# Moving the packed-weight half selection into, and the nibble unpacking within, the vector engine's expert-FFN stage

A Trainium2 kernel in raw Bass, reviewed for correctness before it was run.

## The reference

~~~python
import numpy as np
import jax
import jax.numpy as jnp
def _softmax(x, axis=-1):
    return jax.nn.softmax(x, axis=axis)
def _gelu(x):
    return jax.nn.gelu(x, approximate=True)
def _silu(x):
    return jax.nn.silu(x)
def _sigmoid(x):
    return jax.nn.sigmoid(x)
def _layernorm(x, axis=-1, eps=1e-05):
    m = jnp.mean(x, axis=axis, keepdims=True)
    v = jnp.var(x, axis=axis, keepdims=True)
    return (x - m) / jnp.sqrt(v + eps)
def _scatter_add(tgt, idx, src, axis=0):
    return tgt.at[idx].add(src)
def _segment_sum(src, seg, n):
    return jax.ops.segment_sum(src, seg, n)
kernel_name = 'mk_adaln_ffn_d2_seqx_r8_b57a33'
def setup_inputs(seed: int=0):
    np.random.seed(seed)
    _w = jnp.asarray
    def _rec_inputs():
        import jax
        import jax.numpy as jnp
        _rk = jax.random.key(seed)
        x = -0.000125 + 0.9999 * jax.random.normal(jax.random.fold_in(_rk, 1), (128, 32, 512), jnp.float32)
        _lenS = 32 - jax.random.randint(jax.random.fold_in(_rk, 7), (128,), 0, max(1, 32 // 4) + 1, jnp.int32)
        _lenS2 = 32 - jax.random.randint(jax.random.fold_in(_rk, 8), (128,), 0, max(1, 32 // 4) + 1, jnp.int32)
        cond_128 = 0.0061147 + 1.02565 * jax.random.normal(jax.random.fold_in(_rk, 11), (128, 128), jnp.float32)
        fside_S_0 = -0.022604 + 0.987366 * jax.random.normal(jax.random.fold_in(_rk, 12), (32,), jnp.float32)
        return (x, cond_128, fside_S_0)
    x, cond_128, fside_S_0 = _rec_inputs()
    def _L0_cond_setup():
        import jax, jax.numpy as jnp
        import numpy as np
        from jax import lax
        N, C_IN, L = (32, 32, 512)
        C_OUT, K, GROUPS = (32, 9, 4)
        C_DIM, PAD, STRIDE = (128, 4, 1)
        key = jax.random.key(seed)
        k1, k2, k3, k4, k5 = jax.random.split(key, 5)
        x = jax.random.normal(k1, (N, C_IN, L), dtype=jnp.float32)
        c = jax.random.normal(k2, (N, C_DIM), dtype=jnp.float32)
        weight = jax.random.normal(k3, (C_OUT, C_IN // GROUPS, K), dtype=jnp.float32)
        c_weight = jax.random.normal(k4, (C_OUT, C_DIM), dtype=jnp.float32)
        bias = jax.random.normal(k5, (C_OUT,), dtype=jnp.float32)
        return {'x': x, 'c': c, 'weight': weight, 'c_weight': c_weight, 'bias': bias}
    _L0_cond_all = _L0_cond_setup()
    _L0_cond_in = {k: v for k, v in _L0_cond_all.items() if k in ('weight', 'c_weight')}
    del _L0_cond_all
    def _L0_ffn_setup():
        import jax, jax.numpy as jnp
        import numpy as np
        TOP_K = 2
        key = jax.random.key(seed)
        k0, k1, k2 = jax.random.split(key, 3)
        B, S, D, H, E = (4, 256, 512, 512, 8)
        sc = 1.0 / np.sqrt(D).astype(np.float32)
        x = jax.random.normal(k0, (B, S, D), dtype=jnp.float32)
        W_gate = jax.random.normal(k1, (D, E), dtype=jnp.float32) * sc
        b_gate = jnp.zeros((E,), dtype=jnp.float32)
        W_e = jax.random.normal(k2, (E, D, H), dtype=jnp.float32) * sc
        b_e = jnp.zeros((E, H), dtype=jnp.float32)
        return {'x': x, 'W_gate': W_gate, 'b_gate': b_gate, 'W_e': W_e, 'b_e': b_e}
    _L0_ffn_all = _L0_ffn_setup()
    _L0_ffn_in = {k: v for k, v in _L0_ffn_all.items() if k in ('W_gate', 'b_gate', 'W_e', 'b_e')}
    del _L0_ffn_all
    def _L1_cond_setup():
        import jax, jax.numpy as jnp
        import numpy as np
        K = 8
        T = 1.0
        D_EMBD = 128
        IN_C = 32
        OUT_C = 32
        BS = 32
        H = 512
        HID = 128
        key = jax.random.key(seed)
        ks = jax.random.split(key, 10)
        s = lambda fan_in: 1.0 / np.sqrt(fan_in)
        return {'x': jax.random.normal(ks[0], (BS, IN_C, H), dtype=jnp.float32), 'embedding': jax.random.normal(ks[1], (BS, D_EMBD), dtype=jnp.float32), 'W0': jax.random.normal(ks[2], (D_EMBD, HID), dtype=jnp.float32) * s(D_EMBD), 'b0': jnp.zeros((HID,), dtype=jnp.float32), 'W1': jax.random.normal(ks[3], (HID, HID), dtype=jnp.float32) * s(HID), 'b1': jnp.zeros((HID,), dtype=jnp.float32), 'W2': jax.random.normal(ks[4], (HID, K), dtype=jnp.float32) * s(HID), 'b2': jnp.zeros((K,), dtype=jnp.float32), 'weight': jax.random.normal(ks[5], (K, OUT_C, IN_C, 1), dtype=jnp.float32) * s(IN_C), 'bias_k': jax.random.normal(ks[6], (K, OUT_C), dtype=jnp.float32) * 0.1}
    _L1_cond_all = _L1_cond_setup()
    _L1_cond_in = {k: v for k, v in _L1_cond_all.items() if k in ('W0', 'b0', 'W1', 'b1', 'W2', 'b2', 'weight', 'bias_k')}
    del _L1_cond_all
    def _L1_ffn_setup():
        import jax, jax.numpy as jnp
        import numpy as np
        B, S, IN, OUT = (4, 256, 512, 512)
        PACK = 8
        def _dequant(qweight, scales, zeros):
            qw = jax.lax.bitcast_convert_type(qweight, jnp.uint32)
            shifts = jnp.arange(PACK, dtype=jnp.uint32) * jnp.uint32(4)
            nib = qw[:, None, :] >> shifts[None, :, None] & jnp.uint32(15)
            q = nib.reshape(-1, qw.shape[1]).astype(jnp.float32)
            return scales[:, 0][None, :] * q - zeros[:, 0][None, :]
        key = jax.random.key(seed)
        k1, k2, k3, k4, k5 = jax.random.split(key, 5)
        x = jax.random.normal(k1, (B, S, IN), dtype=jnp.float32)
        qweight = jax.random.randint(k2, (IN // PACK, OUT), 0, 2147483647, dtype=jnp.int32)
        scales = jax.random.uniform(k3, (OUT, 1), dtype=jnp.float32, minval=0.005, maxval=0.02)
        zeros = jax.random.uniform(k4, (OUT, 1), dtype=jnp.float32, minval=0.0, maxval=0.15)
        bias = jax.random.normal(k5, (OUT,), dtype=jnp.float32) * 0.02
        return {'x': x, 'qweight': qweight, 'scales': scales, 'zeros': zeros, 'bias': bias}
    _L1_ffn_all = _L1_ffn_setup()
    _L1_ffn_in = {k: v for k, v in _L1_ffn_all.items() if k in ('qweight', 'scales', 'zeros', 'bias')}
    del _L1_ffn_all
    return {'x': x, 'cond_128': cond_128, 'fside_S_0': fside_S_0, 'L0_cond_weight': _L0_cond_in['weight'], 'L0_cond_c_weight': _L0_cond_in['c_weight'], 'L0_ffn_W_gate': _L0_ffn_in['W_gate'], 'L0_ffn_b_gate': _L0_ffn_in['b_gate'], 'L0_ffn_W_e': _L0_ffn_in['W_e'], 'L0_ffn_b_e': _L0_ffn_in['b_e'], 'L1_cond_W0': _L1_cond_in['W0'], 'L1_cond_b0': _L1_cond_in['b0'], 'L1_cond_W1': _L1_cond_in['W1'], 'L1_cond_b1': _L1_cond_in['b1'], 'L1_cond_W2': _L1_cond_in['W2'], 'L1_cond_b2': _L1_cond_in['b2'], 'L1_cond_weight': _L1_cond_in['weight'], 'L1_cond_bias_k': _L1_cond_in['bias_k'], 'L1_ffn_qweight': _L1_ffn_in['qweight'], 'L1_ffn_scales': _L1_ffn_in['scales'], 'L1_ffn_zeros': _L1_ffn_in['zeros'], 'L1_ffn_bias': _L1_ffn_in['bias']}
def reference(x, cond_128, fside_S_0, L0_cond_weight, L0_cond_c_weight, L0_ffn_W_gate, L0_ffn_b_gate, L0_ffn_W_e, L0_ffn_b_e, L1_cond_W0, L1_cond_b0, L1_cond_W1, L1_cond_b1, L1_cond_W2, L1_cond_b2, L1_cond_weight, L1_cond_bias_k, L1_ffn_qweight, L1_ffn_scales, L1_ffn_zeros, L1_ffn_bias):
    import jax
    import jax.numpy as jnp
    def _L0_cond_ref(x, c, weight, c_weight, bias):
        import jax, jax.numpy as jnp
        import numpy as np
        from jax import lax
        N, C_IN, L = (32, 32, 512)
        C_OUT, K, GROUPS = (32, 9, 4)
        C_DIM, PAD, STRIDE = (128, 4, 1)
        out = lax.conv_general_dilated(x, weight, window_strides=(STRIDE,), padding=[(PAD, PAD)], dimension_numbers=('NCH', 'OIH', 'NCH'), feature_group_count=GROUPS)
        ctx = jnp.einsum('nd,od->no', c, c_weight)
        out = out + ctx[:, :, None] + bias[None, :, None]
        return out
    def _L0_ffn_ref(x, W_gate, b_gate, W_e, b_e):
        import jax, jax.numpy as jnp
        import numpy as np
        TOP_K = 2
        logits = x @ W_gate + b_gate
        _, top_idx = jax.lax.top_k(logits, TOP_K)
        y_all = jax.nn.relu(jnp.einsum('bsd,edh->bseh', x, W_e) + b_e)
        y = jnp.take_along_axis(y_all, top_idx[..., None], axis=2)
        return y.mean(axis=2)
    def _L1_cond_ref(x, embedding, W0, b0, W1, b1, W2, b2, weight, bias_k):
        import jax, jax.numpy as jnp
        import numpy as np
        K = 8
        T = 1.0
        D_EMBD = 128
        IN_C = 32
        OUT_C = 32
        BS = 32
        H = 512
        HID = 128
        h = jax.nn.gelu(embedding @ W0 + b0, approximate=False)
        h = jax.nn.gelu(h @ W1 + b1, approximate=False)
        att = jax.nn.softmax((h @ W2 + b2) / T, axis=-1)
        agg_w = jnp.einsum('bk,koi->boi', att, weight[..., 0])
        agg_b = att @ bias_k
        out = jnp.einsum('boi,bih->boh', agg_w, x) + agg_b[:, :, None]
        return out
    def _L1_ffn_ref(x, qweight, scales, zeros, bias):
        import jax, jax.numpy as jnp
        import numpy as np
        B, S, IN, OUT = (4, 256, 512, 512)
        PACK = 8
        def _dequant(qweight, scales, zeros):
            qw = jax.lax.bitcast_convert_type(qweight, jnp.uint32)
            shifts = jnp.arange(PACK, dtype=jnp.uint32) * jnp.uint32(4)
            nib = qw[:, None, :] >> shifts[None, :, None] & jnp.uint32(15)
            q = nib.reshape(-1, qw.shape[1]).astype(jnp.float32)
            return scales[:, 0][None, :] * q - zeros[:, 0][None, :]
        W = _dequant(qweight, scales, zeros)
        out = jnp.einsum('bsi,io->bso', x, W) + bias
        return out
    x = x + _L0_ffn_ref(_L0_cond_ref(x, cond_128, L0_cond_weight, L0_cond_c_weight, fside_S_0), L0_ffn_W_gate, L0_ffn_b_gate, L0_ffn_W_e, L0_ffn_b_e)
    x = x + _L1_ffn_ref(_L1_cond_ref(x, cond_128, L1_cond_W0, L1_cond_b0, L1_cond_W1, L1_cond_b1, L1_cond_W2, L1_cond_b2, L1_cond_weight, L1_cond_bias_k), L1_ffn_qweight, L1_ffn_scales, L1_ffn_zeros, L1_ffn_bias)
    return x
_drawn_inputs = setup_inputs
def setup_inputs(seed=0):
    import zlib
    import numpy as np
    out = dict(_drawn_inputs(seed))
    spreads = {'L0_ffn_b_gate': (0.0, 2.0),
     'L0_ffn_b_e': (0.0, 2.0),
     'L1_cond_b0': (0.0, 0.1),
     'L1_cond_b1': (0.0, 0.1),
     'L1_cond_b2': (0.0, 0.1)}
    factors = {'L1_cond_bias_k': 2.823, 'L1_ffn_bias': 64.0}
    for name, (base, spread) in spreads.items():
        noise = np.random.default_rng([zlib.crc32(name.encode()), seed]).standard_normal(out[name].shape)
        drawn = base * np.exp(spread * noise) if base else spread * noise
        out[name] = jnp.asarray(drawn.astype(out[name].dtype))
    for name, factor in factors.items():
        out[name] = (out[name] * factor).astype(out[name].dtype)
    return out
~~~

## The kernel before

This version passed the check below.

Parts that the change does not touch are left out, as marked.

~~~python
from contextlib import ExitStack
import numpy as np
import concourse.bass as bass
from concourse import mybir
F32 = mybir.dt.float32
BF16 = mybir.dt.bfloat16
F32R = mybir.dt.float32r
I32 = mybir.dt.int32
U32 = mybir.dt.uint32
ALU = mybir.AluOpType
ACT = mybir.ActivationFunctionType
AX = mybir.AxisListType
P = 128
N, C, L = 128, 32, 512
SUB = P // C
NG = N // SUB
TAPS, PAD, CG = 9, 4, 8
PH = L // P
B = 32
MH = P // B
SHIFTS = 3
KW = TAPS + 2 * (PH - 1)
E = 8
REGION = P + N * C
NT = (2 * N * C - E) // P + E
U = 4
XR = 4
RK = 2 * B
# ... lines 29 to 45 left out
def build_program(nc, x, cond, fside, conv_w, ctx_w, w_gate, b_gate, w_e, b_e,
                  w0, b0, w1, b1, w2, b2, mix_w, mix_b, qweight, scales, zeros, bias, out):
    ctx = ExitStack()
    with ctx:
        def sb(name, shape, dt=F32):
            return ctx.enter_context(nc.sbuf_tensor(name, shape, dt))
        def sem(name):
            return ctx.enter_context(nc.semaphore(name))
        def dram(name, shape):
            return nc.dram_tensor(name, shape, F32, kind="Internal").ap()
# ... lines 56 to 162 left out
        bank = [ctx.enter_context(nc.psum_tensor(f"bank{i}", [P, 512], F32)) for i in range(8)]
# ... lines 164 to 252 left out
        N_CONSTS = 12
        WARM_START, WARM = 8, 34
        N_NIBBLES = 7 + 4 * 2
        N_DEQ = N_NIBBLES + 3 + 3 + 3 + 9
        CTX_FIRST = 2 * P
# ... lines 258 to 392 left out
            act.wait_ge(ident_ready, 2)
            act.copy(g0[:, 0:1], ident[:, 0:1])
            act.wait_ge(convw_in, 16 * (C // CG))
            pick_taps(act.copy, range(PH // 2, PH), act_taps)
            def step1(g, j):
                a = g + 1
                if live(a, NG):
                    wait(act, ph_done, a + 1)
                    wait(act, conv_done, a - 1)
                    act.copy(phases[:, (j + 1) % 2, :, 1:P + 1].rearrange("k s (h l) -> k h s l", h=MH),
                             ps_ph[:, :].rearrange("k (h s l) -> k h s l", h=MH, s=SUB)).then_inc(ph_ready, 1)
                a = g - 1
                if live(a, NG):
                    ja = (j - 1) % U
                    wait(act, tok_done, a + 1)
                    wait(act, scattered[ja], (a - ja) * (32 // U))
                    act.copy(htok[:, ja, :].rearrange("t (h p l) -> t p h l", h=MH, p=PH),
                             ps_tok[:, :].rearrange("t (p h l) -> t p h l", p=PH, h=MH)).then_inc(tok_ready, 1)
                if isinstance(g, int) and g == -1:
                    act.dma_start(bg_bc[:, :], b_gate.rearrange("(a e) -> a e", a=1).to_broadcast((P, E))).then_inc(bg_in, 16)
                    for u in range(2):
                        act.dma_start(words[u:P:2, :], qweight).then_inc(q_in, 16)
                    act.dma_start(scale_bc[:, :], scales.rearrange("n a -> a n").to_broadcast((P, L))).then_inc(q_in, 16)
                    act.dma_start(zero_bc[:, :], zeros.rearrange("n a -> a n").to_broadcast((P, L))).then_inc(q_in, 16)
                    act.dma_start(bias_bc[:, :], bias.rearrange("(a n) -> a n", a=1).to_broadcast((P, L))).then_inc(q_in, 16)
                if isinstance(g, int) and g == lo1 - 1:
                    act.dma_start(be_bc[:, :, :].rearrange("p e n -> p (e n)"),
                                  b_e.rearrange("(a e) n -> a (e n)", a=1).to_broadcast((P, E * L))).then_inc(be_in, 16)
                if isinstance(g, int) and g >= hi1:
                    if g == hi1:
                        act.wait_ge(mlp_in, 16 * 8)
                        act.wait_ge(mlp_mm, 1)
                        act.activation(g0[:, :], ps_misc[:, 0:N], ACT.Gelu, bias=b0_sb[:, 0:1]).then_inc(mlp_ev, 1)
                    if g == hi1 + 1:
                        act.wait_ge(mlp_mm, 2)
                        act.activation(g1[:, :], ps_misc[:, 0:N], ACT.Gelu, bias=b1_sb[:, 0:1]).then_inc(mlp_ev, 1)
                    if g == hi1 + 3:
                        act.wait_ge(mlp_ev, 5)
                        act.activation(att_x[:, :], att[:, :], ACT.Exp, accum_out=att_s[:, 0:1]).then_inc(mlp_ev, 1)
            act.wait_ge(pads_ready, 2)
            stepped(act, step1, -1, lo1, hi1, NG + 1)
            act.wait_ge(lT_ready, 1)
            act.wait_ge(mlp_ev, 11)
            act.dma_start(mixb_d, mixb_sb[:, :]).then_inc(mix_out, 16)
            act.dma_start(mix_d, mix_sb[:, :, :]).then_inc(mix_out, 16)
            def step2(s, j):
                a = s
                if live(a, NT):
                    wait(act, sum_ready, a + 1)
                    wait(act, result_out[j % 2], (a - j % 2) * 8)
                    act.activation(ring_b[:, j % 2, :], ring_a[:, j % 2, :], ACT.Relu, scale=0.5).then_inc(result_ready, 1)
                    wait(act, result_ready, a + 1)
                    act.dma_start(result_d[bass.ds(a * P, P), :], ring_b[:, j % 2, :]).then_inc(result_out[j % 2], 16)
            step2(0, 0)
            act.wait_ge(mixbd_zero, 1)
            act.wait_ge(mix_out, 32)
            act.wait_ge(mixb_one, 1)
            act.dma_start(mixb_row[0:1, :], mixb_d.rearrange("(a n) c -> a (n c)", a=1)).then_inc(mix_in, 16)
            for s in range(SUB):
                rows = slice(s * C, (s + 1) * C)
                act.dma_start(mix_bd[rows, :, rows],
                              mix_d.rearrange("(g s) i o -> s i g o", s=SUB)[s]).then_inc(mix_in, 16)
            stepped(act, step2, 1, lo2, hi2, NT)
            def step3(g, j):
                if live(g, NG):
                    wait(act, terms_done, g + 1)
                    wait(act, low_done, g - 1)
                    act.copy(terms_t[:, j % 2, :], ps_terms[j % 2][0:RK, 0:P]).then_inc(thigh_ready, 1)
                a = g + 1
                if live(a, NG):
                    ja = (j + 1) % 2
                    wait(act, mixed_done, a + 1)
                    wait(act, lin_done, a - 1)
                    act.copy(high[:, ja, :], ps_mix[ja][:, :]).then_inc(high_ready, 1)
                a = g + 2
                if live(a, NG):
                    ja = (j + 2) % 2
                    wait(act, y_ready, a + 1)
                    wait(act, terms_done, a - 1)
                    act.activation(ysum_cols[:, ja, :], is_sum[:, :], ACT.Copy, scale=ysum[:, ja:ja + 1]).then_inc(ysum_ready, 1)
                a = g + 5
                if live(a, NG):
                    ja = (j + 5) % U
                    wait(act, gathered[ja], (a - ja) * (32 // U))
                    act.copy(gidx[:, ja, :], place_i[:, bass.ds(a, 1), :].rearrange("p a k -> p (a k)")).then_inc(gidx_ready, 1)
            act.wait_ge(place_ready, 1)
            stepped(act, step3, -5, lo3, hi3 - U, NG)
        @block.vector
        def _(dve):
            def transpose_x(a, ja):
                wait(dve, x_in[ja], ring_count(a, ja, XR))
                wait(dve, ph_done, a - 1)
                dve.transpose(ring_a[:, ja % 2, :].rearrange("m (h q i) -> m q h i", h=MH, q=PH),
                              xt[:, ja, :].rearrange("c (h l q) -> c q h l", h=MH, q=PH)).then_inc(xT_ready, 1)
            dve.memset(wfull[:, :, :], 0.0).then_inc(wfull_zero, 1)
            dve.wait_ge(condT_done, 2)
            dve.tensor_copy(condT[:, :], ps_misc[:, 0:N]).then_inc(condT_ready, 1)
            dve.tensor_copy(cwT[:, :], ps_misc[:, N:N + C]).then_inc(condT_ready, 1)
            dve.wait_ge(ctx_mm, 1)
            dve.wait_ge(fs_in, 16)
            dve.tensor_tensor(ctx_sb[:, :], ps_misc[:, 0:C], fs_bc[:, :], ALU.add).then_inc(ctx_ready, 1)
            dve.wait_ge(convw_in, 16 * (C // CG))
            pick_taps(dve.tensor_copy, range(PH // 2), dve_taps)
            transpose_x(0, 0)
            for t in range(SHIFTS):
                dve.wait_ge(wT_done, t + 1)
                dve.tensor_copy(wconv[:, t, :, :].rearrange("k p o -> k (p o)"), ps_w[t][:, 0:P]).then_inc(wconv_ready, 1)
            deqs = [0]
            def deq_step(ins):
                deqs[0] += 1
                ins.then_inc(deq, 1)
                dve.wait_ge(deq, deqs[0])
            def pick_halves():
                half = orow[:, 1, :].bitcast(I32)
                odd_part = htok[:, 0, :]
                deq_step(dve.tensor_scalar(odd_i[:, :], lane_i[:, :], 1, None, ALU.bitwise_and))
                deq_step(dve.tensor_copy(odd[:, :], odd_i[:, :]))
                deq_step(dve.tensor_scalar(even[:, :], odd[:, :], -1.0, 1.0, ALU.mult, ALU.add))
                dve.wait_ge(q_in, 16 * 5)
                deq_step(dve.tensor_scalar(half, words[:, :], 16, None, ALU.logical_shift_right))
                deq_step(dve.tensor_scalar(odd_part, half, odd[:, 0:1], None, ALU.mult))
                deq_step(dve.tensor_scalar(half, words[:, :], 65535, None, ALU.bitwise_and))
                deq_step(dve.scalar_tensor_tensor(words[:, :], half, even[:, 0:1], odd_part, ALU.mult, ALU.add))
            def nibbles(j):
                nibble = orow[:, 1, :].bitcast(I32)
                deq_step(dve.tensor_scalar(nibble, words[:, :], 4 * j, 15, ALU.logical_shift_right, ALU.bitwise_and))
                deq_step(dve.tensor_copy(wq[:, j, :], nibble))
            def rank_masks():
                deq_step(dve.tensor_scalar(is_sum[:, :], cls[:, :], 0.0, None, ALU.is_equal))
                deq_step(dve.tensor_scalar(sel_b[:, :], cls[0:2, :], lane[0:2, 0:1], 1.0, ALU.subtract, ALU.is_equal))
                deq_step(dve.tensor_scalar(ones_r[:, :], cls[:, 0:RK], 0.0, 1.0, ALU.mult, ALU.add))
                deq_step(dve.tensor_scalar(cls_i[:, :], lane_i[:, :], B - 1, None, ALU.bitwise_and))
                deq_step(dve.tensor_scalar(cls_i[:, :], cls_i[:, :], 1, None, ALU.logical_shift_right))
                deq_step(dve.tensor_copy(cls_p[:, :], cls_i[:, :]))
                deq_step(dve.tensor_scalar(term[:, 0:1], cls_p[:, :], 0.0, -1.0, ALU.is_equal, ALU.mult))
                for k in range(1, 3):
                    deq_step(dve.tensor_scalar(term[:, k:k + 1], cls_p[:, :], float(k), None, ALU.is_equal))
            full = words[0:RK, :].bitcast(F32)
            full_high = orow[0:RK, 1, :]
            full_low = orow[0:RK, 0, :]
            def rank_sums():
                dve.wait_ge(colsum_done, 1)
                deq_step(dve.tensor_tensor(full, ps_low[0][0:RK, :], scale_bc[0:RK, :], ALU.mult))
                deq_step(dve.scalar_tensor_tensor(full, zero_bc[0:RK, :], float(-L), full, ALU.mult, ALU.add))
                deq_step(dve.tensor_scalar(full, full, term[0:RK, 1:2], None, ALU.mult))
            def rank_rows():
                deq_step(dve.scalar_tensor_tensor(full, zero_bc[0:RK, :], term[0:RK, 0:1], full, ALU.mult, ALU.add))
                deq_step(dve.scalar_tensor_tensor(full, bias_bc[0:RK, :], term[0:RK, 2:3], full, ALU.mult, ALU.add))
                deq_step(dve.tensor_copy(full_high.bitcast(F32R), full))
            def rank_split():
                deq_step(dve.tensor_tensor(full_low, full, full_high, ALU.subtract))
                deq_step(dve.tensor_scalar(full, full_high, even[0:RK, 0:1], None, ALU.mult))
                deq_step(dve.scalar_tensor_tensor(terms_w[:, :], full_low, odd[0:RK, 0:1], full, ALU.mult, ALU.add))
            transpose_x(1, 1)
            dve.wait_ge(consts, N_CONSTS)
            pick_halves()
            dve.wait_ge(bg_in, 16)
            def mix_softmax(step):
                if step == 3:
                    dve.wait_ge(mlp_mm, 3)
                    dve.tensor_tensor(att_n[:, :], ps_misc[:, 0:E], b2_bc[:, :], ALU.add).then_inc(mlp_ev, 1)
                    dve.wait_ge(mlp_ev, 3)
                    dve.tensor_reduce(att_m[:, :], att_n[:, :], AX.X, ALU.max).then_inc(mlp_ev, 1)
                    dve.wait_ge(mlp_ev, 4)
                    dve.tensor_scalar(att[:, :], att_n[:, :], att_m[:, 0:1], None, ALU.subtract).then_inc(mlp_ev, 1)
                if step == 4:
                    dve.wait_ge(mlp_ev, 6)
                    dve.reciprocal(att_r[:, :], att_s[:, :]).then_inc(mlp_ev, 1)
                    dve.wait_ge(mlp_ev, 7)
                    dve.tensor_scalar(att_n[:, :], att_x[:, :], att_r[:, 0:1], None, ALU.mult).then_inc(mlp_ev, 1)
                if step == 5:
                    dve.wait_ge(mlp_mm, 4)
                    dve.tensor_copy(attT[:, :], ps_misc[0:E, 0:N]).then_inc(mlp_ev, 1)
            def step1(g, j):
                a, b = g - 1, g - 2
                ja, jb = (j - 1) % U, (j - 2) % U
                if isinstance(g, int) and g in (0, 2):
                    dve.wait_ge(ctx_in[g // 2], 16)
                if isinstance(g, int) and g >= hi1:
                    mix_softmax(g - hi1)
                if live(g, NG):
                    wait(dve, conv_done, g + 1)
                    wait(dve, tok_done, g - 1)
                    dve.tensor_tensor(hT[:, j % 2, :].rearrange("m (p s o) -> m s p o", p=PH, s=SUB),
                                      ps_conv[j % 2][:, :].rearrange("m (s p o) -> m s p o", s=SUB, p=PH),
                                      ctx_bc[:, bass.ds(g * P, P)].rearrange("m (s a o) -> m s a o", s=SUB, a=1).to_broadcast((P, SUB, PH, C)),
                                      ALU.add).then_inc(hT_ready, 1)
                if live(g + 2, NG):
                    transpose_x(g + 2, (j + 2) % U)
                if live(a, NG):
                    wait(dve, gate_done, a + 1)
                    dve.tensor_tensor(logit[:, :], ps_gate[:, 0:E], bg_bc[:, :], ALU.add).then_inc(logit_ready, 1)
                if live(b, NG):
                    wait(dve, rank_done, b + 1)
                    wait(dve, base_ready, b)
                    dve.tensor_tensor(rank[:, :], ps_rank[:, 0:E], base[:, :], ALU.add).then_inc(rank_ready, 1)
                if live(a, NG):
                    wait(dve, logit_ready, a + 1)
                if live(b, NG):
                    wait(dve, rank_ready, b + 1)
                    dve.tensor_tensor(base[:, :], base[:, :], ps_rank[:, E:2 * E], ALU.add).then_inc(base_ready, 1)
                if live(a, NG):
                    dve.max(top[:, :], logit[:, :]).then_inc(top_ready, 1)
                    wait(dve, top_ready, a + 1)
                if live(b, NG):
                    for k in range(2):
                        dve.scalar_tensor_tensor(picked[:, k, :], iota_e[:, :], expert_of[:, bass.ds(b, 1), k:k + 1].rearrange("p a k -> p (a k)"),
                                                 rank[:, :], ALU.is_equal, ALU.mult,
                                                 accum_out=row_of[:, bass.ds(b, 1), k:k + 1].rearrange("p a k -> p (a k)")).then_inc(row_ready, 1)
                if live(a, NG):
                    dve.max_index(topi[:, :], top[:, :], logit[:, :]).then_inc(topi_ready, 1)
                if live(b, NG):
                    wait(dve, row_ready, 2 * b + 2)
                    wait(dve, scattered[jb], (b - jb) * (32 // U))
                    dve.tensor_scalar(row_i[:, jb, :], row_of[:, bass.ds(b, 1), :].rearrange("p a k -> p (a k)"), 0.0, None, ALU.add).then_inc(rowi_ready, 1)
                if live(a, NG):
                    wait(dve, topi_ready, a + 1)
                    dve.tensor_scalar(expert_of[:, bass.ds(a, 1), :].rearrange("p a k -> p (a k)"), topi[:, 0:2], 0.0, None, ALU.add).then_inc(expert_ready, 1)
                    wait(dve, expert_ready, a + 1)
                    e1, e2 = (expert_of[:, bass.ds(a, 1), k:k + 1].rearrange("p a k -> p (a k)") for k in range(2))
                    dve.tensor_scalar(chosen1[:, :], iota_e[:, :], e1, None, ALU.is_equal).then_inc(chosen1_ready, 1)
                    wait(dve, chosen1_ready, a + 1)
                    wait(dve, rank_done, a - 3)
                    dve.scalar_tensor_tensor(chosen[:, ja, :], iota_e[:, :], e2, chosen1[:, :], ALU.is_equal, ALU.add).then_inc(chosen_ready, 1)
            stepped(dve, step1, 0, lo1, hi1, NG + 2)
            n = [0]
            def then(*stage):
                for ins in stage:
                    ins.then_inc(table, 1)
                n[0] += len(stage)
                dve.wait_ge(table, n[0])
            dve.wait_ge(base_ready, NG)
            then(dve.scalar_tensor_tensor(tint[:, :], base[:, :], float(P - 1), region[:, :], ALU.add, ALU.subtract))
            then(dve.tensor_scalar(tshift[:, :], tint[:, :], 7, None, ALU.logical_shift_right))
            then(dve.tensor_copy(prefix[:, 0, E:], tshift[:, :]))
            for k in range(3):
                then(dve.tensor_tensor(prefix[:, k + 1, E:], prefix[:, k, E:], prefix[:, k, E - (1 << k):2 * E - (1 << k)], ALU.add))
            then(dve.tensor_tensor(tstart[:, :], prefix[:, 3, E:], prefix[:, 0, E:], ALU.subtract),
                 dve.scalar_tensor_tensor(offs[:, :], prefix[:, 3, E:], float(-P), base[:, :], ALU.mult, ALU.add),
                 dve.tensor_scalar(used[:, :], prefix[:, 3, 2 * E - 1:2 * E], lane[:, 0:1], None, ALU.is_gt))
            then(dve.tensor_copy(doffs[:, 0:1], offs[:, 0:1]),
                 dve.tensor_tensor(doffs[:, 1:E], offs[:, 1:E], offs[:, 0:E - 1], ALU.subtract),
                 dve.tensor_scalar(mask[:, :], tstart[:, :], lane[:, 0:1], None, ALU.is_le))
            then(dve.tensor_tensor(mprod[:, :], mask[:, :], doffs[:, :], ALU.mult),
                 dve.tensor_reduce(tsum[:, 1:2], mask[:, :], AX.X, ALU.add))
            then(dve.tensor_reduce(tsum[:, 0:1], mprod[:, :], AX.X, ALU.add),
                 dve.tensor_scalar(tsum[:, 3:4], tsum[:, 1:2], -1.0, None, ALU.add))
            then(dve.scalar_tensor_tensor(tsum[:, 2:3], lane[:, :], float(P), tsum[:, 0:1], ALU.mult, ALU.add))
            then(dve.tensor_scalar(tab_f[:, 0:2], tsum[:, 2:4], used[:, 0:1], None, ALU.mult))
            dve.sem_inc(tab_ready, 1)
            dve.wait_ge(tab_done, 1)
            dve.tensor_copy(tab[:, :], ps_misc[0:2, 256:256 + P]).then_inc(tab_ready, 1)
            for k in range(2):
                dve.wait_ge(mlp_mm, 5 + k)
                src = ps_kernels[k][:, :].rearrange("n (o i) -> n i o", i=C)
                ins = dve.tensor_copy(mix_sb[:, :, k * 16:k * 16 + 16], src)
                if k == 0:
                    ins.then_inc(mlp_ev, 1)
                    dve.wait_ge(mlp_mm, 7)
                    dve.tensor_copy(mixb_sb[:, :], ps_misc[:, 0:C])
                else:
                    ins.then_inc(mlp_ev, 1)
            def find_places(first, last):
                rows2 = row_of[:, :, :].rearrange("p g k -> p (g k)")
                expert2 = expert_of[:, :, :].rearrange("p g k -> p (g k)")
                for e in range(first, last):
                    if e == 0:
                        then(dve.tensor_scalar(shift_s[:, :], expert2, 0.0, offs[:, 0:1], ALU.is_equal, ALU.mult))
                    else:
                        then(dve.tensor_scalar(shift_e[:, :], expert2, float(e), offs[:, e:e + 1], ALU.is_equal, ALU.mult))
                        then(dve.tensor_tensor(shift_s[:, :], shift_s[:, :], shift_e[:, :], ALU.add))
                if last == E:
                    dve.tensor_tensor(place_i[:, :, :].rearrange("p g k -> p (g k)"), rows2, shift_s[:, :], ALU.subtract).then_inc(place_ready, 1)
            dve.wait_ge(be_in, 16)
            dve.wait_ge(head_out, 16 * E)
            dve.wait_ge(tab_ready, 2)
            def step2(s, j):
                a = s + 1
                if live(a, NT):
                    ja = (j + 1) % U
                    wait(dve, list_in[ja], (a - ja) * (64 // U) + 64)
                    wait(dve, exp_done, a - 1)
                    dve.transpose(hT[:, ja % 2, :].rearrange("m (p h r) -> m h p r", p=PH, h=MH),
                                  htok[:, ja, :].rearrange("r (h p l) -> r h p l", h=MH, p=PH)).then_inc(lT_ready, 1)
                if live(s, NT):
                    expert = dve.value_load(tab[1:2, bass.ds(s, 1)], min_val=0, max_val=E - 1)
                    wait(dve, exp_done, s + 1)
                    wait(dve, result_ready, s - 1)
                    dve.tensor_tensor(ring_a[:, j % 2, :], ps_exp[j % 2][:, :],
                                      be_bc[:, bass.ds(expert, 1), :].rearrange("p a n -> p (a n)"), ALU.add).then_inc(sum_ready, 1)
                if isinstance(s, int):
                    tasks = {0: rank_masks, 5: rank_sums, 6: rank_rows, 7: rank_split}
                    if s in tasks:
                        tasks[s]()
                    elif 1 <= s < 5:
                        nibbles(s - 1)
                    elif hi2 <= s < hi2 + 2:
                        find_places((s - hi2) * E // 2, (s - hi2 + 1) * E // 2)
            stepped(dve, step2, -1, lo2, hi2, NT)
            assert deqs[0] == N_DEQ
            dve.wait_ge(mix_in, 16 * (1 + SUB))
            def step3(g, j):
                a, b, c = g + 2, g + 1, g - 1
                ja, jb, jc = (j + 2) % U, (j + 1) % U, (j - 1) % U
                if live(c, NG):
                    wait(dve, lin_done, c + 1)
                    wait(dve, out_ready, c - 3)
                    dve.tensor_tensor(part[:, jc, :], ps_lin[jc % 2][:, :], scale_bc[:, :], ALU.mult).then_inc(scaled_ready, 1)
                if live(a, NG):
                    wait(dve, x3_in[ja], ring_count(a, ja, XR))
                    wait(dve, gathered[ja], (a - ja) * (32 // U) + 32)
                    wait(dve, out_ready, a - 3)
                    dve.tensor_tensor(y_t[:, ja, :], xt[:, ja, :], found[:, ja, 0, :], ALU.add).then_inc(ya_ready, 1)
                if live(c, NG):
                    wait(dve, scaled_ready, c + 1)
                    wait(dve, low_done, c + 1)
                    dve.tensor_tensor(part[:, jc, :], part[:, jc, :], ps_low[jc % 2][:, :], ALU.add).then_inc(part_ready, 1)
                if live(g, NG):
                    wait(dve, thigh_ready, g + 1)
                    lows = terms_t[B:RK, j % 2, :]
                    dve.tensor_tensor(lows, ps_terms[j % 2][B:RK, 0:P], lows.bitcast(F32), ALU.subtract).then_inc(tlow_ready, 1)
                if live(b, NG):
                    wait(dve, high_ready, b + 1)
                    wait(dve, lin_done, b - 1)
                    dve.tensor_tensor(low[:, jb % 2, :], ps_mix[jb % 2][:, :], high[:, jb % 2, :].bitcast(F32), ALU.subtract).then_inc(low_ready, 1)
                if live(a, NG):
                    wait(dve, ya_ready, a + 1)
                    wait(dve, ysum_ready, a - 1)
                    dve.scalar_tensor_tensor(y_t[:, ja, :], y_t[:, ja, :], 1.0, found[:, ja, 1, :], ALU.mult, ALU.add,
                                             accum_out=ysum[:, ja % 2:ja % 2 + 1]).then_inc(y_ready, 1)
            stepped(dve, step3, -2, lo3, hi3, NG + 1)
        @block.tensor
        def _(pe):
            def transpose_phases(a, ja):
                wait(pe, xT_ready, a + 1)
                wait(pe, ph_ready, a)
                for h in range(MH):
                    mm = pe.transpose(ps_ph[:, h * P:(h + 1) * P], ring_a[:, ja % 2, h * P:(h + 1) * P], ident[:, :])
                mm.then_inc(ph_done, 1)
            pe.wait_ge(ident_ready, 2)
            pe.wait_ge(cond_in, 32)
            pe.transpose(ps_misc[:, 0:N], cond_sb[:, :], ident[:, :]).then_inc(condT_done, 1)
            pe.transpose(ps_misc[:, N:N + C], cw_sb[:, :], ident[0:C, 0:C]).then_inc(condT_done, 1)
            pe.wait_ge(condT_ready, 2)
            pe.matmul(ps_misc[:, 0:C], condT[:, :], cwT[:, :], start=True, stop=True).then_inc(ctx_mm, 1)
            for _ in range(WARM_START):
                pe.transpose(bank[0][:, 0:P], ident[:, :], ident[:, :])
            for t in range(SHIFTS):
                pe.wait_ge(dve_taps, t + 1)
                pe.wait_ge(act_taps, t + 1)
                for p in range(PH):
                    mm = pe.transpose(ps_w[t][:, p * C:(p + 1) * C],
                                      wsel[:, t * PH + p, :, :].rearrange("o q i -> o (q i)"), ident[0:C, 0:C])
                mm.then_inc(wT_done, 1)
            transpose_phases(0, 0)
            for _ in range(WARM_START):
                pe.transpose(bank[0][:, 0:P], ident[:, :], ident[:, :])
            def mix_layers(step):
                if step == 0:
                    pe.wait_ge(mlp_in, 16 * 8)
                    pe.matmul(ps_misc[:, 0:N], w0_sb[:, :], condT[:, :], start=True, stop=True).then_inc(mlp_mm, 1)
                if step == 1:
                    pe.wait_ge(mlp_ev, 1)
                    pe.matmul(ps_misc[:, 0:N], w1_sb[:, :], g0[:, :], start=True, stop=True).then_inc(mlp_mm, 1)
                if step == 2:
                    pe.wait_ge(mlp_ev, 2)
                    pe.matmul(ps_misc[:, 0:E], g1[:, :], w2_sb[:, :], start=True, stop=True).then_inc(mlp_mm, 1)
                if step == 4:
                    pe.wait_ge(mlp_ev, 8)
                    pe.transpose(ps_misc[0:E, 0:N], att_n[:, :], ident[:, :]).then_inc(mlp_mm, 1)
                if step == NG + 1 - hi1:
                    pe.wait_ge(mlp_ev, 9)
                    for k in range(2):
                        pe.matmul(ps_kernels[k][:, :], attT[:, :], mixw_sb[:, k * 512:(k + 1) * 512], start=True, stop=True).then_inc(mlp_mm, 1)
                    pe.matmul(ps_misc[:, 0:C], attT[:, :], mixb_w[:, :], start=True, stop=True).then_inc(mlp_mm, 1)
            def step1(g, j):
                if live(g, NG):
                    wait(pe, ph_ready, g + 1)
                    wait(pe, hT_ready, g - 1)
                    if isinstance(g, int) and g == 0:
                        pe.wait_ge(wconv_ready, SHIFTS)
                    for s in range(SUB):
                        for t in range(SHIFTS):
                            mm = pe.matmul(ps_conv[j % 2][:, s * P:(s + 1) * P], phases[:, j % 2, s, t:t + P],
                                           wconv[:, t, :, :].rearrange("k p o -> k (p o)"),
                                           start=(t == 0), stop=(t == SHIFTS - 1))
                    mm.then_inc(conv_done, 1)
                if live(g + 1, NG):
                    transpose_phases(g + 1, j + 1)
                a = g - 2
                if live(a, NG):
                    ja = (j - 2) % U
                    wait(pe, chosen_ready, a + 1)
                    wait(pe, base_ready, a)
                    pe.matmul(ps_rank[:, 0:E], before[:, :], chosen[:, ja, :], start=True, stop=True)
                    pe.matmul(ps_rank[:, E:2 * E], ones[:, :], chosen[:, ja, :], start=True, stop=True).then_inc(rank_done, 1)
                a = g - 1
                if live(a, NG):
                    ja = (j - 1) % U
                    wait(pe, hT_ready, a + 1)
                    wait(pe, logit_ready, a)
                    if isinstance(a, int) and a == 0:
                        pe.wait_ge(gate_in, 16)
                        pe.wait_ge(consts, N_CONSTS)
                    for p in range(PH):
                        mm = pe.matmul(ps_gate[:, 0:P], hT[:, ja % 2, p * P:(p + 1) * P], wg[:, p, :],
                                       start=(p == 0), stop=(p == PH - 1))
                    mm.then_inc(gate_done, 1)
                    wait(pe, tok_ready, a)
                    for p in range(PH):
                        mm = pe.transpose(ps_tok[:, p * P:(p + 1) * P], hT[:, ja % 2, p * P:(p + 1) * P], ident[:, :])
                    mm.then_inc(tok_done, 1)
                if isinstance(g, int) and g >= hi1:
                    mix_layers(g - hi1)
            stepped(pe, step1, 0, lo1, hi1, NG + 2)
            pe.wait_ge(tab_ready, 1)
            pe.transpose(ps_misc[0:2, 256:256 + P], tab_f[:, :], ident[:, :]).then_inc(tab_done, 1)
            for _ in range(WARM):
                pe.transpose(bank[6][:, 0:P], ident[:, :], ident[:, :])
            pe.wait_ge(tab_ready, 2)
            pe.wait_ge(we_in, 16 * E)
            def step2(s, j):
                if live(s, NT):
                    expert = pe.value_load(tab[1:2, bass.ds(s, 1)], min_val=0, max_val=E - 1)
                    wait(pe, lT_ready, s + 1)
                    wait(pe, sum_ready, s - 1)
                    for p in range(PH):
                        mm = pe.matmul(ps_exp[j % 2][:, :], hT[:, j % 2, p * P:(p + 1) * P],
                                       we[:, bass.ds(expert, 1), p, :].rearrange("m a n -> m (a n)"),
                                       start=(p == 0), stop=(p == PH - 1))
                    mm.then_inc(exp_done, 1)
                if isinstance(s, int) and s == 5:
                    pe.wait_ge(deq, N_NIBBLES + 9)
                    for q in range(4):
                        mm = pe.matmul(ps_low[0][0:RK, :], ones_r[:, :], wq[:, q, :], start=(q == 0), stop=(q == 3))
                    mm.then_inc(colsum_done, 1)
            stepped(pe, step2, 0, lo2, hi2, NT)
            pe.wait_ge(mix_in, 16 * (1 + SUB))
            pe.wait_ge(deq, N_DEQ)
            def step3(g, j):
                a = g + 1
                if live(a, NG):
                    ja = (j + 1) % U
                    wait(pe, y_ready, a + 1)
                    wait(pe, low_ready, a - 1)
                    for q in range(4):
                        mm = pe.matmul(ps_mix[ja % 2][:, q * P:(q + 1) * P], y_t[:, ja, q:L:4],
                                       mix_bd[:, bass.ds(a, 1), :].rearrange("c a t -> c (a t)"), start=True, stop=True)
                    mm.then_inc(mixed_done, 1)
                if live(g, NG):
                    wait(pe, low_ready, g + 1)
# ... lines 844 to 860 left out
_INS = ['x', 'cond_128', 'fside_S_0', 'L0_cond_weight', 'L0_cond_c_weight', 'L0_ffn_W_gate', 'L0_ffn_b_gate',
# ... lines 862 to 864 left out
def kernel(**inputs):
# ... lines 866 to 869 left out
    for name in _INS:
        a = np.ascontiguousarray(inputs[name])
        arrays[f"in_{name}"] = a
        args.append(nc.dram_tensor(f"in_{name}", a.shape, mybir.dt.from_np(a.dtype), kind="ExternalInput").ap())
    result = nc.dram_tensor("out", (N, C, L), F32, kind="ExternalOutput").ap()
# ... lines 875 to 878 left out
~~~

## The change

The change takes the selection of 16-bit halves of the packed layer-1 weights off the vector engine's path before the first stage, so that convolution work need not wait for the quantised weights to arrive. The selection now runs at trip 1 of the expert stage, where unrolled trips already carry dequantisation work. The four nibble extractions are packed two to a trip into trips 2 and 3. All unpacking is therefore still done before the column-sum matmul at trip 5, and the total of dequantisation steps stays the same.

~~~diff
--- before.py
+++ after.py
@@ -544,9 +544,8 @@
                 deq_step(dve.tensor_scalar(full, full_high, even[0:RK, 0:1], None, ALU.mult))
                 deq_step(dve.scalar_tensor_tensor(terms_w[:, :], full_low, odd[0:RK, 0:1], full, ALU.mult, ALU.add))
             transpose_x(1, 1)
             dve.wait_ge(consts, N_CONSTS)
-            pick_halves()
             dve.wait_ge(bg_in, 16)
             def mix_softmax(step):
                 if step == 3:
                     dve.wait_ge(mlp_mm, 3)
@@ -680,13 +679,14 @@
                     wait(dve, result_ready, s - 1)
                     dve.tensor_tensor(ring_a[:, j % 2, :], ps_exp[j % 2][:, :],
                                       be_bc[:, bass.ds(expert, 1), :].rearrange("p a n -> p (a n)"), ALU.add).then_inc(sum_ready, 1)
                 if isinstance(s, int):
-                    tasks = {0: rank_masks, 5: rank_sums, 6: rank_rows, 7: rank_split}
+                    tasks = {0: rank_masks, 1: pick_halves, 5: rank_sums, 6: rank_rows, 7: rank_split}
                     if s in tasks:
                         tasks[s]()
-                    elif 1 <= s < 5:
-                        nibbles(s - 1)
+                    elif s in (2, 3):
+                        nibbles(2 * s - 4)
+                        nibbles(2 * s - 3)
                     elif hi2 <= s < hi2 + 2:
                         find_places((s - hi2) * E // 2, (s - hi2 + 1) * E // 2)
             stepped(dve, step2, -1, lo2, hi2, NT)
             assert deqs[0] == N_DEQ
~~~

## The check

The check is the build for the chip, then a run in the instruction-level simulator with its race detector on. The run must end, and the outputs must be finite and agree with the reference within bounds. The ways it can end:

A. it passes
B. a data race: two accesses to the same memory (SBUF, PSUM or DRAM) that nothing orders, a PSUM bank conflict among them
C. a semaphore race: a wait that different increments can meet, or an increment or clear that is not ordered with a wait and can change what the wait sees
D. deadlock or hang: instructions wait on each other for ever, whether the build finds the cycle, the simulator stops, or the run times out
E. NaN or inf turns up in an output or on the way
F. wrong values: finite, but they differ from the reference by more than the check allows
G. a read of memory that was never written or still holds another tile's data, or an access out of bounds
H. the build refuses the kernel: no space, an operand or instruction that the hardware rules do not allow, or a check of the builder such as low-precision accumulation
I. the chip stops the program with an error

## The review, before the run

**Scratch of the moved code.** `pick_halves` uses two borrowed buffers: `half = orow[:, 1, :].bitcast(I32)` and `odd_part = htok[:, 0, :]`. Both were idle at the old call site. Both must be idle at the new one too.

**`htok[:, 0, :]`, old place.** ScalarE first writes slot 0 in stage 1 after `wait(act, tok_done, a + 1)`. That needs `hT_ready`, which VectorE raises only after `pick_halves`. The old use was ordered.

**`htok[:, 0, :]`, new place.** In `step2`, `htok` is the four-slot landing ring for token lists. VectorE does `wait(dve, list_in[ja], (a - ja) * (64 // U) + 64)` and then transposes `htok[:, ja, :]`. With `U = 4`, tiles 0, 4, 8 and so on land in slot 0. The VectorE trips are:
- s = -1: waits for `list_in[0]` at 64, transposes tile 0, and `lT_ready` becomes 1. Slot 0 is now free for tile 4.
- s = 0: transposes tile 1, `lT_ready` becomes 2, then `rank_masks` runs.
- s = 1: transposes tile 2, `lT_ready` becomes 3, adds the bias for tile 1, then runs `pick_halves`.
- s = 3: waits for `list_in[0]` at (4-0)*16+64 = 128 and transposes tile 4 from slot 0.

The loader is in lines not shown. A four-deep ring needs only tile 0's transpose, `lT_ready >= 1`, before it refills slot 0. That count is reached two trips before `pick_halves`.

At s = 1 VectorE has waited for only 64 on `list_in[0]`. Nothing orders its write `tensor_scalar(odd_part, half, odd[:, 0:1], ...)`, or the later read of `odd_part`, against the DMA that fills slot 0 with tile 4. For the order to hold, the loader would have to wait for an event after the last read of `odd_part`, such as `lT_ready >= 4`. That would leave the ring almost no prefetch.

Both timings are bad. If the DMA lands first, tile 4's tokens are replaced by zeros on even partitions and by integers up to 65535 on odd ones. If it lands between the write and the read, `words` is corrupted. The DMA skill page, "DMA: Bandwidth & Descriptors", says only the full completion count shows that the data has landed, and that wait comes two trips later. The race detector should report the pair before any output is compared.

**`orow[:, 1, :]`.** `nibbles` already used it as scratch in these trips, and the visible stage-2 results go through `ring_a` and `ring_b`. Safe.

**`words`, `odd`, `even`.** `wait_ge(q_in, 16 * 5)` matches two `words` loads plus scales, zeros and bias. `nibbles` starts at s = 2, after the pick. `odd` and `even` are next used in `rank_split` at s = 7. Safe.

**`deq` counts.** `rank_masks` gives 9, `pick_halves` 7 and four `nibbles` 8, which makes 24 by the end of s = 3. PE waits for `N_NIBBLES + 9` = 24 at its s = 5. The later steps add 3 + 3 + 3, so the total is 33 = `N_DEQ`, and the assert holds. Each step waits on its own increment.

**Dispatch.** Trips 2 and 3 call `nibbles(0..3)` once each: 2s-4 and 2s-3 give 0, 1, 2, 3. Trip 4 is empty. The earlier task dictionary already needed integer trips up to 7.

**Deadlock.** PE at s = 5 needs `lT_ready` 6, raised by VectorE at s = 4, and `deq` 24 from s = 3. `rank_sums` then waits for `colsum_done`. There is no cycle.

**PSUM, shapes, dtypes.** The moved code touches no PSUM bank, and its operands are unchanged, so the build should accept it.

**Least trusted place.** `odd_part = htok[:, 0, :]` executed at trip 1 of `step2`.

Chances: A 4%, B 87%, C 1%, D 2%, E 1%, F 4%, G 1%, H 0%, I 0%.

Forecast: B.

## The result

The version failed with a data race.

~~~text
RaceCondition: Single-core race (core 0)
WRITE(htok) without proper synchronization with prior op WRITE(htok) that updates list_in0 to 80, but this WRITE only waited on list_in0 >= 64. The prior op is SDMA packets on HWDGE queue of SP (qSPDynamicHW) engines 0,1,2,3,4,5,6,7,8,9,10,11,12,13,14,15 (#73 on engine 0).
Prior Instruction I-244 :  SP DMACopy out=[dt.float32@htok_set:[[2048, 32], [128, 4], [1, 128]], R64[SP_bcreg0_lo:SP_bcreg0_hi]] in=[dt.float32@lists_d_set:R[SP_tmp_242][[512, 32], [16384, 4], [1, 128]], R64[SP_bcreg0_lo:SP_bcreg0_hi]] queue=qSPDynamicHW mode=Copy oob_is_err=True cce_op=AluOpType.bypass single_packet=False ant_dge_precooked=True  update:S[list_in0]+=16
Current Instruction I-2422 : DVE TensorScalarPtr wait:S[deq]>=13 out=[dt.float32@htok_set:[[2048, 128], [1, 512]]] in=[dt.int32@orow_set+512:[[1024, 128], [1, 512]], dt.float32@odd_set:[[1, 128], [1, 1]]] op0=AluOpType.mult reverse0=False op1=AluOpType.bypass reverse1=False apply_transpose=False is_tensor_scalar_addr=False is_scalar_tensor_tensor=False is_tensor_tensor_scan=False negate_second_output=False  update:S[deq]++1
~~~

## The repair

A later version passed the same check. Against the failing version:

~~~diff
--- before.py
+++ after.py
@@ -498,19 +498,19 @@
                 dve.wait_ge(wT_done, t + 1)
                 dve.tensor_copy(wconv[:, t, :, :].rearrange("k p o -> k (p o)"), ps_w[t][:, 0:P]).then_inc(wconv_ready, 1)
             deqs = [0]
             def deq_step(ins):
                 deqs[0] += 1
                 ins.then_inc(deq, 1)
                 dve.wait_ge(deq, deqs[0])
             def pick_halves():
                 half = orow[:, 1, :].bitcast(I32)
-                odd_part = htok[:, 0, :]
+                odd_part = orow[:, 0, :]
                 deq_step(dve.tensor_scalar(odd_i[:, :], lane_i[:, :], 1, None, ALU.bitwise_and))
                 deq_step(dve.tensor_copy(odd[:, :], odd_i[:, :]))
                 deq_step(dve.tensor_scalar(even[:, :], odd[:, :], -1.0, 1.0, ALU.mult, ALU.add))
                 dve.wait_ge(q_in, 16 * 5)
                 deq_step(dve.tensor_scalar(half, words[:, :], 16, None, ALU.logical_shift_right))
                 deq_step(dve.tensor_scalar(odd_part, half, odd[:, 0:1], None, ALU.mult))
                 deq_step(dve.tensor_scalar(half, words[:, :], 65535, None, ALU.bitwise_and))
                 deq_step(dve.scalar_tensor_tensor(words[:, :], half, even[:, 0:1], odd_part, ALU.mult, ALU.add))
             def nibbles(j):
~~~

## Why

**The fault.** `pick_halves` borrows `odd_part = htok[:, 0, :]` as scratch. The change removed its call from before stage 1 and ran it from `tasks = {0: rank_masks, 1: pick_halves, ...}` in `step2`. At the old place slot 0 of `htok` was idle. ScalarE's first write there needs `tok_done`, which depends on `hT_ready`, and VectorE raises `hT_ready` only after the old call. In stage 2 `htok` is a four-slot ring that DMAs fill with token lists.

**The count on `list_in0`.** VectorE waits with `wait(dve, list_in[ja], (a - ja) * (64 // U) + 64)`. With `U = 4`, tile 0 needs 64 and tile 4 needs (4 - 0) * 16 + 64 = 128, so one fill is worth 64. The reported DMA covers 32 partitions and adds 16, so four such pieces make one fill. The step from 64 to 80 is therefore the first piece of the second fill, tile 4 in slot 0.

**Where VectorE stands.** It waits for 64 on `list_in[0]` at s = -1. At s = 0 and s = 1 it waits on `list_in[1]` and `list_in[2]`. It does not ask for 128 until s = 3. Its transpose of tile 0 at s = -1 raises `lT_ready` and leaves slot 0 free for a refill.

**Which instruction.** The reported write waits on `S[deq]>=13`. `rank_masks` at s = 0 makes 9 steps. `pick_halves` then makes `odd_i`, `odd`, `even` and the first `half`, which brings the count to 13. The next step is `tensor_scalar(odd_part, half, odd[:, 0:1], None, ALU.mult)`, which matches the printed operands: output `htok_set`, inputs `orow_set+512` and `odd_set`. So the write belongs to trip s = 1. It had waited for `list_in0 >= 64`, while the DMA in the same bytes raises the count to 80. Nothing orders the two writes, and the tool stops there.

**The repair.** One line changes: `odd_part = orow[:, 0, :]`. The other half of `orow` was already the scratch for `half` and for `nibbles`. In the printed code the first half is next used as `full_low` in `rank_split` at s = 7, on the same engine and after `wait_ge(deq, ...)` on every step. No DMA printed in stage 2 writes `orow`, since results go through `ring_a` and `ring_b`. The repair takes the scratch out of the DMA ring, so it is a cure and does not merely hide the report. The later version passed the check.

The move to trip 1, the pairing of `nibbles` in trips 2 and 3 and the `deq` totals stay as they were in the repaired version, so the new schedule passes the check once the scratch is no longer a slot of the ring. The old schedule with the old scratch also passed. The fault needed the new place and the old buffer together.

**Not settled.** The loader's own wait is not printed, so how early it may refill slot 0 is inferred from the ring depth and the report. The tool names the DMA write as the prior op, but the run stopped at the report, so no wrong output value was shown. Whether the later read of `odd_part` would have been reported as well is not run.

## On a chip

It would do harm on a chip whenever the refill falls before the write or between the write and the read of `odd_part`: tile 4's tokens would be overwritten, or `words` would take token data; a refill after that read would be harmless. This rests on the code and on the Trainium skill's "DMA: Bandwidth & Descriptors", by which landing is known only from the full semaphore count; no chip run is shown.

## The review in hindsight

The review was right. The deciding step was to ask of each borrowed scratch buffer whether it is idle at the new call site, and then to list VectorE's waits trip by trip: "At s = 1 VectorE has waited for only 64 on `list_in[0]`." The report names the same instruction and the same count.

It also reasoned soundly about the missing loader. It stated what the loader would have to wait for, an event after the last read of `odd_part` such as `lT_ready >= 4`, to order the two, and noted that this would leave the ring almost no prefetch.

Two details are loose. "Both timings are bad" leaves out the third order, a refill after `odd_part` has been read, which does no damage. The phrase "integers up to 65535" overstates the range: `qweight` is drawn from 0 up to 2147483647, so a right shift by 16 gives at most 32767. Neither touches the forecast.

## What to carry to other kernels

When a block of code moves to another stage, list every buffer it borrows as scratch and find each one's owner at the new place, because a buffer idle in one stage may be a DMA ring in the next. For a ring slot, compare the semaphore value the engine has already waited for with the value the next refill will produce, and where the refill's value is higher, check that the loader waits for an event after the borrowed use before it issues that refill; here the write had waited for 64, the refill raised the count to 80, and the tool found nothing that ordered the two. Correct step counts and data order within the moved block say nothing about who else writes its scratch.
